# Order of the last setup matmuls that share the scan's PSUM bank

A Trainium2 kernel in raw Bass, reviewed for correctness before it was run.

## The reference

~~~python
import numpy as np
import jax
import jax.numpy as jnp
def _softmax(x, axis=-1):
    return jax.nn.softmax(x, axis=axis)
def _gelu(x):
    return jax.nn.gelu(x, approximate=True)
def _silu(x):
    return jax.nn.silu(x)
def _sigmoid(x):
    return jax.nn.sigmoid(x)
def _layernorm(x, axis=-1, eps=1e-05):
    m = jnp.mean(x, axis=axis, keepdims=True)
    v = jnp.var(x, axis=axis, keepdims=True)
    return (x - m) / jnp.sqrt(v + eps)
def _scatter_add(tgt, idx, src, axis=0):
    return tgt.at[idx].add(src)
def _segment_sum(src, seg, n):
    return jax.ops.segment_sum(src, seg, n)
kernel_name = 'mk_recurrent_d1_jaxref_r2_cd6356'
def setup_inputs(seed: int=0):
    np.random.seed(seed)
    _w = jnp.asarray
    def _L0_attn_setup():
        import jax, jax.numpy as jnp
        import numpy as np
        from jax.scipy.linalg import expm
        EPS = 1e-05
        def _layernorm(x, g, b):
            m = x.mean(-1, keepdims=True)
            v = ((x - m) ** 2).mean(-1, keepdims=True)
            return (x - m) / jnp.sqrt(v + EPS) * g + b
        H, S, K = (512, 64, 3)
        B, T = (4, 2048)
        key = jax.random.key(seed)
        ks = jax.random.split(key, 12)
        sc = 0.02
        inp = {'x': jax.random.normal(ks[0], (B, T, H), jnp.float32), 'A': -jnp.abs(jax.random.normal(ks[1], (S, S), jnp.float32) * sc), 'dt_A': jnp.asarray(0.1, jnp.float32), 'B_w': jax.random.normal(ks[2], (S, H), jnp.float32) * sc, 'B_b': jnp.zeros((S,), jnp.float32), 'C_w': jax.random.normal(ks[3], (S, H), jnp.float32) * sc, 'C_b': jnp.zeros((S,), jnp.float32), 'D_w': jax.random.normal(ks[4], (H, S), jnp.float32) * sc, 'D_b': jnp.zeros((H,), jnp.float32), 'conv_w': jax.random.normal(ks[5], (H, 1, K), jnp.float32) * sc, 'conv_b': jnp.zeros((H,), jnp.float32), 'gate_w': jax.random.normal(ks[6], (2 * H, H), jnp.float32) * sc, 'gate_b': jnp.zeros((2 * H,), jnp.float32), 'ln_in_g': jnp.ones((H,), jnp.float32), 'ln_in_b': jnp.zeros((H,), jnp.float32), 'ln_st_g': jnp.ones((S,), jnp.float32), 'ln_st_b': jnp.zeros((S,), jnp.float32)}
        return inp
    _L0_attn_in = _L0_attn_setup()
    def _L0_ffn_setup():
        import jax, jax.numpy as jnp
        import numpy as np
        key = jax.random.key(seed)
        k1, k2, k3, k4, k5 = jax.random.split(key, 5)
        d_in, d_out, r = (512, 512, 32)
        x = jax.random.normal(k1, (8, 4096, d_in), dtype=jnp.float32)
        W = jax.random.normal(k2, (d_out, d_in), dtype=jnp.float32) * (1.0 / np.sqrt(d_in))
        b = jax.random.normal(k3, (d_out,), dtype=jnp.float32) * 0.01
        V_r = jax.random.normal(k4, (d_in, r), dtype=jnp.float32) * (1.0 / np.sqrt(d_in))
        C = jax.random.normal(k5, (d_out, r), dtype=jnp.float32) * (1.0 / np.sqrt(r))
        return {'x': x, 'W': W, 'b': b, 'V_r': V_r, 'C': C}
    _L0_ffn_in = _L0_ffn_setup()
    _d = {'L0_attn_x': _L0_attn_in['x'], 'L0_attn_A': _L0_attn_in['A'], 'L0_attn_dt_A': _L0_attn_in['dt_A'], 'L0_attn_B_w': _L0_attn_in['B_w'], 'L0_attn_B_b': _L0_attn_in['B_b'], 'L0_attn_C_w': _L0_attn_in['C_w'], 'L0_attn_C_b': _L0_attn_in['C_b'], 'L0_attn_D_w': _L0_attn_in['D_w'], 'L0_attn_D_b': _L0_attn_in['D_b'], 'L0_attn_conv_w': _L0_attn_in['conv_w'], 'L0_attn_conv_b': _L0_attn_in['conv_b'], 'L0_attn_gate_w': _L0_attn_in['gate_w'], 'L0_attn_gate_b': _L0_attn_in['gate_b'], 'L0_attn_ln_in_g': _L0_attn_in['ln_in_g'], 'L0_attn_ln_in_b': _L0_attn_in['ln_in_b'], 'L0_attn_ln_st_g': _L0_attn_in['ln_st_g'], 'L0_attn_ln_st_b': _L0_attn_in['ln_st_b'], 'L0_ffn_W': _L0_ffn_in['W'], 'L0_ffn_b': _L0_ffn_in['b'], 'L0_ffn_V_r': _L0_ffn_in['V_r'], 'L0_ffn_C': _L0_ffn_in['C']}
    _x0 = _d['L0_attn_x']
    _d['L0_attn_x'] = jax.random.normal(jax.random.fold_in(jax.random.key(seed), 1), (8, 2048, 512), dtype=_x0.dtype)
    del _x0
    return _d
def reference(L0_attn_x, L0_attn_A, L0_attn_dt_A, L0_attn_B_w, L0_attn_B_b, L0_attn_C_w, L0_attn_C_b, L0_attn_D_w, L0_attn_D_b, L0_attn_conv_w, L0_attn_conv_b, L0_attn_gate_w, L0_attn_gate_b, L0_attn_ln_in_g, L0_attn_ln_in_b, L0_attn_ln_st_g, L0_attn_ln_st_b, L0_ffn_W, L0_ffn_b, L0_ffn_V_r, L0_ffn_C):
    def _L0_attn_ref(x, A, dt_A, B_w, B_b, C_w, C_b, D_w, D_b, conv_w, conv_b, gate_w, gate_b, ln_in_g, ln_in_b, ln_st_g, ln_st_b):
        import jax, jax.numpy as jnp
        import numpy as np
        from jax.scipy.linalg import expm
        EPS = 1e-05
        def _layernorm(x, g, b):
            m = x.mean(-1, keepdims=True)
            v = ((x - m) ** 2).mean(-1, keepdims=True)
            return (x - m) / jnp.sqrt(v + EPS) * g + b
        Bt, T, H = x.shape
        K = conv_w.shape[-1]
        pad = K // 2
        x_norm = _layernorm(x, ln_in_g, ln_in_b)
        xc = jnp.transpose(x_norm, (0, 2, 1))
        xc = jax.lax.conv_general_dilated(xc, conv_w, window_strides=(1,), padding=[(pad, pad)], dimension_numbers=('NCH', 'OIH', 'NCH'), feature_group_count=H)
        xc = xc + conv_b[None, :, None]
        x_norm = x_norm + jnp.transpose(xc, (0, 2, 1))
        gate_all = x_norm @ gate_w.T + gate_b
        gate, input_gate = (gate_all[..., :H], gate_all[..., H:])
        gate = jax.nn.sigmoid(gate)
        Bm = x_norm * jax.nn.sigmoid(input_gate) @ B_w.T + B_b
        Cm = x_norm @ C_w.T + C_b
        A_bar = expm(dt_A * A)
        def step(state, bc):
            b_t, c_t = bc
            s = state @ A_bar + b_t
            s = _layernorm(s, ln_st_g, ln_st_b)
            return (s, c_t * s)
        state0 = jnp.zeros((Bt, A.shape[0]), x.dtype)
        _, ys = jax.lax.scan(step, state0, (jnp.transpose(Bm, (1, 0, 2)), jnp.transpose(Cm, (1, 0, 2))))
        ssm = jnp.transpose(ys, (1, 0, 2))
        ssm = ssm @ D_w.T + D_b
        return ssm * gate
    def _L0_ffn_ref(x, W, b, V_r, C):
        import jax, jax.numpy as jnp
        import numpy as np
        base = jnp.einsum('bsd,od->bso', x, W) + b
        correction = jnp.einsum('bsr,or->bso', jnp.einsum('bsd,dr->bsr', x, V_r), C)
        return base + correction
    x = L0_attn_x
    xn = _layernorm(x, axis=-1)
    s = _L0_attn_ref(xn, L0_attn_A, L0_attn_dt_A, L0_attn_B_w, L0_attn_B_b, L0_attn_C_w, L0_attn_C_b, L0_attn_D_w, L0_attn_D_b, L0_attn_conv_w, L0_attn_conv_b, L0_attn_gate_w, L0_attn_gate_b, L0_attn_ln_in_g, L0_attn_ln_in_b, L0_attn_ln_st_g, L0_attn_ln_st_b)
    g = _silu(_L0_ffn_ref(xn, L0_ffn_W, L0_ffn_b, L0_ffn_V_r, L0_ffn_C))
    x = x + s * g
    return x
_drawn_inputs = setup_inputs
def setup_inputs(seed=0):
    import zlib
    import numpy as np
    out = dict(_drawn_inputs(seed))
    spreads = {'L0_attn_B_b': (0.0, 1.356),
     'L0_attn_C_b': (0.0, 0.482),
     'L0_attn_D_b': (0.0, 0.1),
     'L0_attn_conv_b': (0.0, 0.8),
     'L0_attn_gate_b': (0.0, 2.0),
     'L0_attn_ln_in_g': (1.0, 0.6),
     'L0_attn_ln_in_b': (0.0, 0.8),
     'L0_attn_ln_st_g': (1.0, 0.586),
     'L0_attn_ln_st_b': (0.0, 0.556)}
    factors = {'L0_attn_A': 64.0,
     'L0_attn_B_w': 3.975,
     'L0_attn_conv_w': 8.0,
     'L0_attn_gate_w': 3.423,
     'L0_ffn_b': 64.0}
    for name, (base, spread) in spreads.items():
        noise = np.random.default_rng([zlib.crc32(name.encode()), seed]).standard_normal(out[name].shape)
        drawn = base * np.exp(spread * noise) if base else spread * noise
        out[name] = jnp.asarray(drawn.astype(out[name].dtype))
    for name, factor in factors.items():
        out[name] = (out[name] * factor).astype(out[name].dtype)
    return out
~~~

## The kernel before

This version failed with a data race:

~~~text
PsumBankConflict: PSUM bank conflict (core 0): DVE READ(bank0) and the earlier PE WRITE(bank0) both use PSUM bank 0, partitions 0-31, and nothing orders them: the earlier instruction is PE instruction #135 and engine DVE is only synchronized with PE instructions through #134. Two engines may not access one 2048-byte PSUM bank within the same 32-partition quadrant at the same time, reads included and whether or not their bytes overlap (here partitions 0-7 on PE and 0-63 on DVE): the bank is one single-ported RAM per partition and the hardware does not arbitrate. On trn2 the NEFF runs to completion and NRT reports TRAINIUM_NC_ERROR_TYPE_PSUM_COLLISION (NRT_EXEC_COMPLETED_WITH_ERR, code 1004), a colliding read can return corrupted data and a colliding Activation or DVE write is mostly dropped; measured for every pairing of a PE write, an Activation read or write and a DVE read or write in one block, clean across quadrants and across banks. Order the two with a semaphore wait, or put them on different banks. (neuron-cc's scheduler fences such pairs, in a pass concourse does not run; Tile serializes the accesses to each PSUM bank.)
Prior Instruction I-6672 :  PE Matmult out=[dt.float32@bank0_set:[[512, 8], [1, 128]]] in=[dt.float32@Dcat_set+64:[[192, 64], [1, 128]], dt.float32@vT_set:[[8, 64], [1, 8]]] start_tensor_calc=True stop_tensor_calc=True tile_size=(64, 32) tile_position=(0, 0)  update:S[p_ready]++1
[cut]
~~~

Parts that the change does not touch are left out, as marked.

~~~python
from contextlib import ExitStack
import numpy as np
import concourse.bass as bass
from concourse import mybir
ALU = mybir.AluOpType
ACT = mybir.ActivationFunctionType
F32 = mybir.dt.float32
I32 = mybir.dt.int32
AX_X = mybir.AxisListType.X
P = 128
B = 8
T = 2048
H = 512
S = 64
R = 32
KH = H // P
CT = 64
NC = T // CT
TOK = B * CT
NJ = TOK // P
BJ = B // NJ
EPS = 1e-5
SQUARINGS = 20
WIDE = S + 1
TERMS = 12
NQ = 4
QT = CT // NQ
PAIRS = CT // 2
CR, CE, CD, CM, CM2, SLOT = 0, 1, 2, 2 + S, 2 + 2 * S, 2 + 3 * S
OUT = [f"out{j}" for j in range(NJ)]
D_IN = [f"d_in{q}" for q in range(NQ)]
W_IN = [f"w_in{q}" for q in range(NQ)]
VEC = ["ln_g", "ln_b", "conv_w0", "conv_w1", "conv_w2", "conv_b", "gate_b", "in_gate_b", "ffn_b"]
SMALL = {"A": (0, S), "AT": (S, S), "st_g": (2 * S, 1), "st_b": (2 * S + 1, 1), "C_b": (2 * S + 2, 1),
         "dt": (2 * S + 3, 1), "pow": (2 * S + 4, SQUARINGS), "inv": (2 * S + 4 + SQUARINGS, SQUARINGS)}
SMALL_W = 2 * S + 4 + 2 * SQUARINGS
T_USERS = [("z", k, "A") for k in range(KH)] + [("wr", 0, "C")] + [("x", k, "A") for k in range(KH)] \
    + [("o", j, "C") for j in range(NJ)] + [("d", h, "A") for h in range(2)]
M_USERS = [("ffn", m, "F") for m in range(KH)] + [("ssm", m, "C") for m in range(KH)] \
    + [("ig", m, "A") for m in range(KH)] + [("b", 0, "A")] + [("gate", m, "F") for m in range(KH)] \
    + [("c", 0, "A")]
PE_Z = (3, 3, 6, 6)
PE_FFN = (0, 1, 2, 4) + (5, 7, 8, 9) + tuple(range(10, 18))
PE_W = range(9, 13)
PE_X = (18, 18, 21, 21)
PE_SSM = (19, 20, 22, 23)
PE_IG = range(25, 41)
PE_O = range(30, 46)
PE_B = range(41, 45)
PE_GATE = range(45, 61)
PE_D = (46, 48, 50, 52)
PE_C = range(60, 64)
V_CONV = (7, 9, 10, 11, 13, 15, 19, 21)
V_SILU = (6, 8, 12, 14, 16, 18, 20, 22)
V_YS = 17
V_SG = (23, 25, 27, 29)
V_STATS = (32, 34, 36, 38, 40, 42, 44, 46)
V_AGGR = 48
V_XG = (31, 35, 39, 43)
V_ADD = (37, 41, 45, 47)
V_G = (51, 55, 59, 63)
POOL_LN = (49, 49, 50, 51, 52, 53, 54, 54, 55, 56, 57, 58, 59, 60, 60, 61)
PE_IG_FIRST = (19, 20, 22, 23) + (25, 26, 27, 28) + (30, 31, 32, 33) + (35, 36, 37, 38)
PE_GATE_LAST = (27, 28, 29, 31) + (32, 34, 35, 37) + (38, 40, 41, 43) + (44, 46, 47, 49)
V_G_LAST = (35, 39, 49, 53)
PE_WPRIME = (0, 1, 4, 5)
DVE_WPRIME = (1, 2, 5, 6)
PE_HALO = (2, 2, 3, 3)
DVE_EDGES = 6
PE_Z0 = (6, 6, 7, 7)
DVE_CONV = (8, 9, 10, 11)
# ... lines 72 to 75 left out
def build(nc, x, ident_d, gateT_d, WT_d, VT_d, CrT_d, BT_d, CwT_d, DT_d, vec_d, small_d, Bb_d, out):
    with ExitStack() as ctx:
        def sb(name, shape, dt=F32):
            return ctx.enter_context(nc.sbuf_tensor(name, shape, dt))
        def sem(name):
            return ctx.enter_context(nc.semaphore(name))
        ident = sb("ident", [P, P])
        gateT = sb("gateT", [P, KH, 2 * H])
        WT = sb("WT", [P, KH, H])
        BT = sb("BT", [P, KH, P])
        CwT = sb("CwT", [P, KH, P])
        DT = sb("DT", [P, H])
# ... lines 88 to 97 left out
        AC = sb("AC", [S, S])
        MT = sb("MT", [S, S])
        Dcat = sb("Dcat", [P, 3 * S])
        M3 = sb("M3", [S, S])
        Mscan = sb("Mscan", [P, 2, 2 * S])
        vT = sb("vT", [S, B])
        st_b_wide = sb("st_b_wide", [S, P])
        xa = sb("xa", [P, NJ, H])
# ... lines 106 to 116 left out
        G = [sb(f"G{p}", [P, KH, TOK]) for p in range(2)]
# ... lines 118 to 131 left out
        banks = [ctx.enter_context(nc.psum_tensor(f"bank{n}", [P, TOK], F32)) for n in range(8)]
        scanP = banks[0]
        tbank = {}
        for n, (what, k, _) in enumerate(T_USERS):
# ... lines 136 to 141 left out
        names = """held consts bt_in gate_in weights_in halo_in xa_in xc_in dve_cleared pool_cleared pe_setup dve_setup halo_zeroed xc_cleared m_in wprime_mm wprime_done bt_steps
            p_ready r_ready w_ready q_ready wT_ready rest_ready
            stats_done mv_done ln_done z_done zfill y_done halo_y t1_done conv_half xnorm_done xn_done xfill xnT_done
            ig_mm igs_done xg_done b_mm dT_done dfill dtok_done c_mm cT_done
# ... lines 146 to 196 left out
        def _(sp):
# ... lines 198 to 251 left out
            for h in range(2):
                sp.dma_start(Mscan[0:32, h, 0:S], Dcat[32 * h:32 * h + 32, 2 * S:]).then_inc(s["m_in"], 16)
                sp.dma_start(Mscan[0:32, h, S:], M3[32 * h:32 * h + 32, :]).then_inc(s["m_in"], 16)
            for q in range(NQ - 1):
# ... lines 256 to 280 left out
            with sp.Fori(1, NC // 2 - 1) as pair:
                i = sp.snap(2 * pair)
                iteration(i, "ASFC", True)
                iteration(i + 1, "ASFC", True)
            iteration(NC - 2, "AFC", False)
            iteration(NC - 1, "FC", False)
# ... lines 287 to 355 left out
        def _(act):
# ... lines 357 to 461 left out
            def iteration(i, p, parts):
                A, F, C = ("A" in parts), ("F" in parts), ("C" in parts)
# ... lines 464 to 515 left out
        def _(dve):
# ... lines 517 to 521 left out
            V = nc.vector
# ... lines 523 to 525 left out
            V.memset(Mscan[:], 0.0)
            V.memset(Dcat[:], 0.0)
            V.memset(BT[:], 0.0)
            V.memset(CwT[:], 0.0)
# ... lines 530 to 607 left out
            def even_step(i, t):
# ... lines 609 to 615 left out
                square_sum(i, t)
                wait_for(dve, "p_ready", PAIRS, i, t // 2 + 1)
                V.scalar_tensor_tensor(out=dw[0:B, t, CM:SLOT], in0=scanP[0:B, 0:2 * S], scalar=r,
                                       in1=dw[0:B, t, CM:SLOT], op0=ALU.mult, op1=ALU.add
                                       ).then_inc(s["rest_ready"], 1)
# ... lines 621 to 631 left out
            link(V.tensor_scalar(As[:].rearrange("p a b -> p (a b)"), small[:, 0:2 * S], sm("dt"), None, ALU.mult))
            link(V.tensor_reduce(absrow[:, 0:1], As[:, 0, :], AX_X, ALU.add, apply_absolute_value=True))
            dve.wait_ge(s["pe_setup"], 1)
            link(V.tensor_reduce(absrow[0:1, 1:2], scanP[0:1, 0:S], AX_X, ALU.max))
            dve.wait_ge(s["pe_setup"], 2)
            link(V.tensor_copy(absrow[:, 2:3], scanP[0:S, 0:1]))
            link(V.tensor_scalar(mask[:], sm("pow"), absrow[:, 2:3], None, ALU.is_lt))
            link(V.tensor_scalar(pick[:], mask[:], -1.0, 1.0, ALU.mult, ALU.add))
# ... lines 640 to 644 left out
            link(V.tensor_copy(XX[:, 0, :], ident[0:S, 0:S]))
            V.tensor_copy(Dcat[0:S, 0:S], ident[0:S, 0:S])
            assert done[0] == SETUP_SERIES
            for n in range(TERMS, 0, -1):
                dve.wait_ge(s["pe_setup"], 3 + TERMS - n)
                link(V.scalar_tensor_tensor(out=XX[:, 0, :], in0=scanP[0:S, 0:S], scalar=1.0 / n,
                                            in1=ident[0:S, 0:S], op0=ALU.mult, op1=ALU.add))
                for first, stage, src in ((2, 0, xc), (7, 1, xa)):
# ... lines 653 to 660 left out
            dve.wait_ge(s["pe_setup"], 3 + TERMS)
            link(V.tensor_copy(XX[:, 1, :], scanP[0:S, 0:S]))
            for n in range(SQUARINGS):
                dve.wait_ge(s["pe_setup"], 4 + TERMS + n)
                link(V.copy_predicated(XX[:].rearrange("p a b -> p (a b)"),
                                       mask[:, n:n + 1].bitcast(I32).to_broadcast([S, 2 * S]),
                                       scanP[0:S, 0:2 * S]))
                if n == 0:
                    aggregate(1)
# ... lines 670 to 703 left out
            link(V.tensor_scalar(AC[:], XX[:, 0, :], absrow[:, 6:7], None, ALU.add))
            link(V.tensor_scalar(Dcat[0:S, S:2 * S], AC[:], sm("st_g"), None, ALU.mult))
            link(V.tensor_scalar(st_b_wide[:], st_b_wide[:], sm("st_b"), None, ALU.mult))
            link(V.tensor_reduce(absrow[0:1, 7:8], Bb[:], AX_X, ALU.add))
            link(V.tensor_scalar(absrow[0:1, 7:8], absrow[0:1, 7:8], -1.0 / S, None, ALU.mult))
            link(V.tensor_scalar(Bb[:], Bb[:], absrow[0:1, 7:8], None, ALU.add))
            assert done[0] == SETUP_M
            for m in range(len(DVE_XG0), KH):
                gated_x(0, m, 0)
            dve.wait_ge(s["pe_setup"], SQ_END + 1)
            link(V.tensor_copy(dbias[0:S, :], scanP[0:S, 0:1]))
            link(V.tensor_copy(MT[:], scanP[0:S, S:2 * S]))
            link(V.tensor_copy(vT[:], scanP[0:S, 2 * S:2 * S + B]))
            dve.wait_ge(s["pool_cleared"], 3)
            link(V.tensor_copy(dw[0:B, CT - 1, CM:CM2], scanP[0:B, 3 * S:4 * S]))
            dve.wait_ge(s["pe_setup"], SQ_END + 2)
            link(V.tensor_copy(Dcat[0:S, 2 * S:], scanP[0:S, 4 * S:5 * S]))
            dve.wait_ge(s["pe_setup"], SQ_END + 3)
            link(V.tensor_copy(M3[:], scanP[0:S, 5 * S:6 * S]))
            assert done[0] == SETUP_END
            def iteration(i, p, parts):
                A, F, C = ("A" in parts), ("F" in parts), ("C" in parts)
                gate_at = V_G if A else V_G_LAST
                for t in range(CT):
                    if F:
                        (odd_step if t % 2 else even_step)(i, t)
                    if "S" in parts:
                        if t in V_STATS:
                            bn_stats(i + 3, *divmod(V_STATS.index(t), 2))
                        if t == V_AGGR:
                            aggregate(i + 3)
                    if A:
                        if t in V_CONV:
                            k, second = divmod(V_CONV.index(t), 2)
                            if second:
                                right_tap(i + 1, k, 1 - p)
                            else:
                                left_tap(i + 1, k)
                        if t in V_XG:
                            gated_x(i + 1, V_XG.index(t), 1 - p)
                    if F:
                        if t in V_SILU:
                            silu(i, *divmod(V_SILU.index(t), 2), p)
                        if t in gate_at:
                            whole_gate(i, gate_at.index(t), p)
                    if C:
                        if t == V_YS:
                            state_times_c(i - 1, 1 - p)
                        if t in V_SG:
                            gated_ssm(i - 1, V_SG.index(t), 1 - p)
                        if t in V_ADD:
                            add_x(i - 1, V_ADD.index(t))
            iteration(0, 0, "ASF")
            iteration(1, 1, "ASFC")
            with dve.Fori(1, NC // 2 - 1) as pair:
                i = dve.snap(2 * pair)
                iteration(i, 0, "ASFC")
                iteration(i + 1, 1, "ASFC")
            iteration(NC - 2, 0, "AFC")
            iteration(NC - 1, 1, "FC")
            iteration(NC, 0, "C")
        @block.tensor
        def _(pe):
            mm = nc.tensor.matmul
            tp = nc.tensor.transpose
            def fill_z(c, k, i, middle):
                wait_for(pe, "z_done", NJ, c + 1, NJ)
                wait_bank(pe, T_USERS, "z", k, i, middle)
                for j in range(NJ):
                    ins = tp(tbank["z", k][:, P * j:P * j + P], z[:, j, P * k:P * k + P], ident[:])
                ins.then_inc(s["zfill"], 1)
            def fill_x(c, k, i, middle):
                wait_for(pe, "xn_done", NJ, c, NJ)
                wait_bank(pe, T_USERS, "x", k, i, middle)
                for j in range(NJ):
                    ins = tp(tbank["x", k][:, P * j:P * j + P], z[:, j, P * k:P * k + P], ident[:])
                ins.then_inc(s["xfill"], 1)
            def fill_w(c, j, i, middle):
                if j == 0:
                    wait_for(pe, "wr_done", NQ, c, NQ)
                    wait_bank(pe, T_USERS, "wr", 0, i, middle)
                    hold(pe)
                ins = tp(tbank["wr", 0][:, P * j:P * j + P], wr[:, j, :], ident[:])
                if j == NJ - 1:
                    ins.then_inc(s["wrfill"], 1)
            def fill_o(c, j, m, i, middle):
                if m == 0:
                    wait_for(pe, "sg_done", KH, c, KH)
                    wait_bank(pe, T_USERS, "o", j, i, middle)
                ins = tp(tbank["o", j][:, P * m:P * m + P], sgT[:, m, P * j:P * j + P], ident[:])
                if m == KH - 1:
                    ins.then_inc(s["ofill"], 1)
            def fill_d(c, q, i, middle):
                if q == 0:
                    wait_for(pe, "dT_done", 1, c, 1)
                if q % 2 == 0:
                    wait_bank(pe, T_USERS, "d", q // 2, i, middle)
                    hold(pe)
                ins = mm(tbank["d", q // 2][:, 3 * S * (q % 2):3 * S * (q % 2 + 1)],
                         dT[:, P * q:P * q + P], Dcat[:],
                         start=True, stop=True)
                if q % 2:
                    ins.then_inc(s["dfill"], 1)
            def ffn(c, m, k, i, middle):
                if k == 0:
                    wait_for(pe, "xnT_done", KH, c, KH)
                    wait_bank(pe, M_USERS, "ffn", m, i, middle)
                ins = mm(mbank["ffn", m][:], WT[:, k, P * m:P * m + P], xnT[:, k, :],
                         start=(k == 0), stop=(k == KH - 1))
                if k == KH - 1:
                    ins.then_inc(s["ffn_mm"], 1)
            def gate(c, m, k, p, i, middle):
                if k == 0:
                    wait_bank(pe, M_USERS, "gate", m, i, middle)
                ins = mm(mbank["gate", m][:], gateT[:, k, P * m:P * m + P], xnorm[p][:, k, :],
                         start=(k == 0), stop=(k == KH - 1))
                if k == KH - 1:
                    ins.then_inc(s["gate_mm"], 1)
            def in_gate(c, m, k, p, i, middle):
                if k == 0:
                    wait_for(pe, "xnorm_done", KH, c, KH)
                    wait_bank(pe, M_USERS, "ig", m, i, middle)
                ins = mm(mbank["ig", m][:], gateT[:, k, H + P * m:H + P * m + P], xnorm[p][:, k, :],
                         start=(k == 0), stop=(k == KH - 1))
                if k == KH - 1:
                    ins.then_inc(s["ig_mm"], 1)
            def b_proj(c, k, i, middle):
                if k == 0:
                    wait_bank(pe, M_USERS, "b", 0, i, middle)
                wait_for(pe, "xg_done", KH, c, k + 1)
                ins = mm(mbank["b", 0][:], BT[:, k, :], xg[:, k, :], start=(k == 0), stop=(k == KH - 1))
                if k == KH - 1:
                    ins.then_inc(s["b_mm"], 1)
            def c_proj(c, k, p, i, middle):
                if k == 0:
                    wait_bank(pe, M_USERS, "c", 0, i, middle)
                ins = mm(mbank["c", 0][:], CwT[:, k, :], xnorm[p][:, k, :],
                         start=(k == 0), stop=(k == KH - 1))
                if k == KH - 1:
                    ins.then_inc(s["c_mm"], 1)
            def ssm(c, m, i, middle):
                if m == 0:
                    wait_for(pe, "ys_done", 1, c, 1)
                wait_bank(pe, M_USERS, "ssm", m, i, middle)
                mm(mbank["ssm", m][:], DT[:, P * m:P * m + P], ys[:],
                   start=True, stop=True).then_inc(s["ssm_mm"], 1)
            def look_ahead(i, u):
                wait_for(pe, "wT_ready", PAIRS, i, u + 1)
                hold(pe)
                mm(scanP[0:WIDE, 0:2 * S], wT[:, 0:WIDE], Mscan[:, 0, :], start=True, stop=False)
                mm(scanP[0:WIDE, 0:2 * S], wT[:, 32:32 + WIDE], Mscan[:, 1, :], start=False, stop=True
                   ).then_inc(s["p_ready"], 1)
            pe.wait_ge(s["consts"], 16 * 4)
            pe.wait_ge(s["dve_setup"], SETUP_VEC + 2)
            tp(scanP[0:1, 0:S], absrow[:, 0:1], ident[0:S, 0:S]).then_inc(s["pe_setup"], 1)
            pe.wait_ge(s["dve_setup"], SETUP_VEC + 3)
            mm(scanP[0:S, 0:1], ones[0:1, 0:S], absrow[0:1, 1:2], start=True, stop=True
               ).then_inc(s["pe_setup"], 1)
            for n in range(TERMS):
                pe.wait_ge(s["dve_setup"], SETUP_SERIES + n)
                mm(scanP[0:S, 0:S], As[:, 1, :], XX[:, 0, :], start=True, stop=True
                   ).then_inc(s["pe_setup"], 1)
            pe.wait_ge(s["dve_setup"], SETUP_SERIES + TERMS)
            tp(scanP[0:S, 0:S], XX[:, 0, :], ident[0:S, 0:S]).then_inc(s["pe_setup"], 1)
            for n in range(SQUARINGS):
                pe.wait_ge(s["dve_setup"], SETUP_SERIES + TERMS + 1 + n)
                mm(scanP[0:S, 0:S], XX[:, 1, :], XX[:, 0, :], start=True, stop=True)
                mm(scanP[0:S, S:2 * S], XX[:, 0, :], XX[:, 1, :], start=True, stop=True
                   ).then_inc(s["pe_setup"], 1)
                for k in range(KH):
                    if PE_HALO[k] == n:
                        fill_z(-1, k, -2, False)
                    if PE_Z0[k] == n:
                        fill_z(0, k, -1, False)
                if n in PE_WPRIME:
                    k = PE_WPRIME.index(n)
                    pe.wait_ge(s["weights_in"], 16 * 3)
                    if k >= 2:
                        pe.wait_ge(s["wprime_done"], k - 1)
                    mm(wbank[k][:], VT[:, P * k:P * k + P], CrT[:], start=True, stop=True
                       ).then_inc(s["wprime_mm"], 1)
                if n == PE_IG0[0]:
                    pe.wait_ge(s["gate_in"], 16 * 3)
                for piece, at in enumerate(PE_IG0):
                    if at == n:
                        in_gate(0, *divmod(piece, KH), 0, -1, False)
                for k in range(KH):
                    if PE_X0[k] == n:
                        fill_x(0, k, -1, False)
            for piece in range(len(PE_IG0), KH * KH):
                in_gate(0, *divmod(piece, KH), 0, -1, False)
            pe.wait_ge(s["bt_steps"], 3)
            for k in range(KH - 1):
                b_proj(0, k, -1, False)
            pe.wait_ge(s["dve_setup"], SETUP_M)
            M, M2 = Dcat[0:S, S:2 * S], Dcat[0:S, 2 * S:3 * S]
            mm(scanP[0:S, 0:1], AC[:], sm("st_b"), start=True, stop=False)
            mm(scanP[0:S, 0:1], Bb[:], ones[0:1, 0:1], start=False, stop=True)
            tp(scanP[0:S, S:2 * S], M, ident[0:S, 0:S])
            mm(scanP[0:S, 2 * S:2 * S + B], AC[:], st_b_wide[:, 0:B], start=True, stop=True)
            mm(scanP[0:B, 3 * S:4 * S], st_b_wide[:, 0:B], AC[:], start=True, stop=True).then_inc(s["pe_setup"], 1)
            b_proj(0, KH - 1, -1, False)
            pe.wait_ge(s["dve_setup"], SETUP_M + 4)
            mm(scanP[0:S, 4 * S:5 * S], MT[:], M, start=True, stop=True).then_inc(s["pe_setup"], 1)
            pe.wait_ge(s["dve_setup"], SETUP_M + 5)
            mm(scanP[0:S, 5 * S:6 * S], MT[:], M2, start=True, stop=True).then_inc(s["pe_setup"], 1)
            mm(scanP[0:B, 0:2 * S], vT[:], Dcat[0:S, S:], start=True, stop=True).then_inc(s["p_ready"], 1)
            for q in range(NQ):
                fill_d(0, q, -1, False)
            for k in range(KH):
                c_proj(0, k, 0, -1, False)
            pe.wait_ge(s["wprime_done"], KH)
            pe.wait_ge(s["m_in"], 64)
            def iteration(i, p, parts, middle):
                A, F, C = ("A" in parts), ("F" in parts), ("C" in parts)
                gate_at = PE_GATE if A else PE_GATE_LAST
                in_gate_at = PE_IG if C else PE_IG_FIRST
                for t in range(CT):
                    if F:
                        if t > 0 and t % 2 == 0:
                            look_ahead(i, t // 2 - 1)
                        if t == 0 and (middle or i > 0):
                            look_ahead(i - 1, PAIRS - 1)
                        if t in PE_FFN:
                            ffn(i, *divmod(PE_FFN.index(t), KH), i, middle)
                    if C:
                        if t in PE_W:
                            fill_w(i - 1, PE_W.index(t), i, middle)
                        if t in PE_SSM:
                            ssm(i - 1, PE_SSM.index(t), i, middle)
                    if A:
                        for k in range(KH):
                            if PE_Z[k] == t:
                                fill_z(i + 1, k, i, middle)
                            if PE_X[k] == t:
                                fill_x(i + 1, k, i, middle)
                    if F and t in gate_at:
                        m, k = divmod(gate_at.index(t), KH)
                        gate(i, m, k, p, i, middle)
                    if C and t in PE_O:
                        fill_o(i - 1, *divmod(PE_O.index(t), KH), i, middle)
                    if A:
                        if t in in_gate_at:
                            in_gate(i + 1, *divmod(in_gate_at.index(t), KH), 1 - p, i, middle)
                        if t in PE_B:
                            b_proj(i + 1, PE_B.index(t), i, middle)
                        if t in PE_D:
                            fill_d(i + 1, PE_D.index(t), i, middle)
                        if t in PE_C:
                            c_proj(i + 1, PE_C.index(t), 1 - p, i, middle)
            iteration(0, 0, "ASF", False)
            iteration(1, 1, "ASFC", False)
            with pe.Fori(1, NC // 2 - 1) as pair:
                i = pe.snap(2 * pair)
                iteration(i, 0, "ASFC", True)
                iteration(i + 1, 1, "ASFC", True)
            iteration(NC - 2, 0, "AFC", False)
            iteration(NC - 1, 1, "FC", False)
            iteration(NC, 0, "C", False)
LN_OPS = 16
SETUP_VEC = 1
SETUP_SERIES = SETUP_VEC + 11
SETUP_M = SETUP_SERIES + TERMS + 1 + SQUARINGS + 8
SETUP_END = SETUP_M + 6
SQ_END = 3 + TERMS + SQUARINGS
def kernel(**inputs):
    import concourse.bacc as _bacc
    from concourse.bass_utils import run_bass_kernel_spmd as _run
    a = {k: np.asarray(v) for k, v in inputs.items()}
    at = {k[len("L0_attn_"):]: v for k, v in a.items() if k.startswith("L0_attn_")}
    blocks = lambda v: v.reshape(KH, P).T
    conv = at["conv_w"].reshape(H, 3)
    parts = {"ln_g": at["ln_in_g"], "ln_b": at["ln_in_b"], "conv_w0": conv[:, 0], "conv_w1": conv[:, 1],
             "conv_w2": conv[:, 2], "conv_b": at["conv_b"], "gate_b": at["gate_b"][:H],
             "in_gate_b": at["gate_b"][H:], "ffn_b": a["L0_ffn_b"]}
    vec = np.stack([blocks(parts[n]) for n in VEC], axis=1)
    powers = np.float32(2.0) ** np.arange(SQUARINGS, dtype=np.float32)
    halves = np.float32(0.5) ** np.arange(1, SQUARINGS + 1, dtype=np.float32)
    small = np.concatenate([
        at["A"], at["A"].T, at["ln_st_g"][:, None], at["ln_st_b"][:, None], at["C_b"][:, None],
        np.broadcast_to(at["dt_A"].reshape(1, 1), (S, 1)),
        np.broadcast_to(powers, (S, SQUARINGS)), np.broadcast_to(halves, (S, SQUARINGS))], axis=1)
    arrays = {
        "x": at["x"], "ident": np.eye(P, dtype=np.float32), "gateT": at["gate_w"].T, "WT": a["L0_ffn_W"].T,
        "VT": a["L0_ffn_V_r"].T, "CrT": a["L0_ffn_C"].T, "BT": at["B_w"].T, "CwT": at["C_w"].T,
        "DT": np.concatenate([at["D_w"].T, at["D_b"][None, :]]), "vec": vec, "small": small, "Bb": at["B_b"].reshape(1, S),
    }
    nc = _bacc.Bacc("TRN2", target_bir_lowering=False, num_devices=1)
    held, args = {}, []
    for name, v in arrays.items():
        v = np.ascontiguousarray(v)
        held[f"in_{name}"] = v
        args.append(nc.dram_tensor(f"in_{name}", v.shape, mybir.dt.from_np(v.dtype), kind="ExternalInput").ap())
    out = nc.dram_tensor("out_0", (B, T, H), F32, kind="ExternalOutput").ap()
    build(nc, *args, out)
    r = _run(nc, [held], core_ids=[0])
    return r.results[0]["out_0"]
~~~

## The change

The recurrence is run two steps at a time: the tensor engine multiplies the current vector by M² and M³ while the normaliser is worked out. Setup builds M, M² and M³ through one PSUM bank, and one extra product, `vT` against `[M, M2]`, stands in for the look-ahead before step 0. The change issues this seed product before the M³ product. The semaphore step that releases the vector engine to copy M³ then comes after every setup write to the bank.

~~~diff
--- before.py
+++ after.py
@@ -905,10 +905,10 @@
             b_proj(0, KH - 1, -1, False)
             pe.wait_ge(s["dve_setup"], SETUP_M + 4)
             mm(scanP[0:S, 4 * S:5 * S], MT[:], M, start=True, stop=True).then_inc(s["pe_setup"], 1)
             pe.wait_ge(s["dve_setup"], SETUP_M + 5)
+            mm(scanP[0:B, 0:2 * S], vT[:], Dcat[0:S, S:], start=True, stop=True).then_inc(s["p_ready"], 1)
             mm(scanP[0:S, 5 * S:6 * S], MT[:], M2, start=True, stop=True).then_inc(s["pe_setup"], 1)
-            mm(scanP[0:B, 0:2 * S], vT[:], Dcat[0:S, S:], start=True, stop=True).then_inc(s["p_ready"], 1)
             for q in range(NQ):
                 fill_d(0, q, -1, False)
             for k in range(KH):
                 c_proj(0, k, 0, -1, False)
~~~

## The check

The check is the build for the chip, then a run in the instruction-level simulator with its race detector on. The run must end, and the outputs must be finite and agree with the reference within bounds. The ways it can end:

A. it passes
B. a data race: two accesses to the same memory (SBUF, PSUM or DRAM) that nothing orders, a PSUM bank conflict among them
C. a semaphore race: a wait that different increments can meet, or an increment or clear that is not ordered with a wait and can change what the wait sees
D. deadlock or hang: instructions wait on each other for ever, whether the build finds the cycle, the simulator stops, or the run times out
E. NaN or inf turns up in an output or on the way
F. wrong values: finite, but they differ from the reference by more than the check allows
G. a read of memory that was never written or still holds another tile's data, or an access out of bounds
H. the build refuses the kernel: no space, an operand or instruction that the hardware rules do not allow, or a check of the builder such as low-precision accumulation
I. the chip stops the program with an error

## The review, before the run

**Bank 0 (`scanP`), setup tail.** PE writes it. DVE is the only reader in the code shown.

The old conflict had a plain cause. DVE copied M3 after `dve.wait_ge(s["pe_setup"], SQ_END + 3)`, while the seed matmul was issued after the matmul that gives that increment. In the new order:

- PE waits for `SETUP_M + 5`. The DVE links after `SETUP_M` are dbias 1, MT 2, vT 3, dw 4, M2 into `Dcat` 5 and M3 6. At 5, DVE has finished its read of columns 4S:5S, and its next bank-0 read sits behind `SQ_END + 3`.
- The seed matmul writes `scanP[0:B, 0:2 * S]`. It reads `vT` (link 3) and `Dcat[0:S, S:]`, whose M half precedes `SETUP_M` and whose M2 half is link 5. All are covered by the wait.
- The M3 matmul writes columns 5S:6S and increments `pe_setup`. Matmuls complete in program order, so `SQ_END + 3` covers the seed write as well.
- The next PE write to bank 0 is `look_ahead(0, 0)` at t = 2. It waits for `wT_ready`, which should come from DVE's step work, after both the M3 copy and the t = 0 read. The increment itself is not shown.

**Accumulation bits.** The M3 matmul's `start=True` clears the bank's bits in quadrants 0 and 1 while the seed result is still unread. As the Trainium skill's PSUM page says, only bits are cleared, not data. The seed group is closed and nothing accumulates on it. The squarings and the five-part setup group already place closed groups side by side like this. The next writer, `look_ahead`, starts afresh.

**Overlap of columns.** 0:128 and 320:384 are disjoint, and 6S = 384 fits the 512 columns.

**`p_ready`.** It is incremented once in setup and once per `look_ahead`. Step t of chunk i waits through `wait_for(dve, "p_ready", PAIRS, i, t // 2 + 1)`.

- Chunk 0, t = 0 needs 1, which setup gives.
- Chunk 0, t = 2 needs 2, and `look_ahead(0, 0)` supplies the second.
- Chunk 1, t = 0 needs 33, which is 1 + 31 in chunk 0 plus `look_ahead(0, 31)` at the head of chunk 1.

The sole visible waiter is DVE, already past `SQ_END + 3`, so the earlier increment releases nothing early.

**`pe_setup` and deadlock.** The number and order of `pe_setup` increments are unchanged. Link 5 needs only `SQ_END + 2`, which precedes PE's wait. Link 6 needs the M3 matmul, which has no further wait. No cycle arises.

**`Mscan` and `m_in`.** Four DMAs of 16 make 64, matching `pe.wait_ge(s["m_in"], 64)`. SP's wait before reading `Dcat` and `M3` is not shown. The DVE link count it would use has not moved.

**Algebra of the seed.** With w₋₁M = v stored in `dw[0:B, CT - 1, CM:CM2]` and an initial multiplier of −1 (its setting is not shown), the seed must be `[vM, vM2]`. `vT.T @ Dcat[0:S, S:]` gives exactly that. Reordering does not alter any operand or value.

**Steady state of bank 0.** DVE's even-step read comes after `p_ready`. PE's next write comes after `wT_ready`, expected from the following odd step. The two halves of `look_ahead` use `start=True` then `start=False` over identical rows and columns, so accumulation is right. DVE's next write to `wT` should follow a `p_ready` wait that covers both matmuls.

**Least trusted.** The main loop deserves the least trust. The old version stopped in setup, so that failure says nothing about the pair scheme beyond it. The bodies of `odd_step`, `square_sum`, `hold` and `wait_bank`, and the fill of all 128 rows of `wT` that `wT[:, 32:32 + WIDE]` reads, are not shown. A second ordering gap there would appear only now. Nothing visible points to one.

Chances: A 0.66, B 0.14, C 0.03, D 0.04, E 0.03, F 0.05, G 0.03, H 0.01, I 0.01.

Forecast: A

## The result

The version deadlocked.

~~~text
DeadlockException: Deadlock detected!
simulate(): machine quiescent with 19 timeline(s) still parked — deadlock:
  core 0 I-119: parked on SemWait { wait: SyncWait { sync_type: semaphore, id: 119, ant_name: Some("r_ready"), wait_mode: sem_ge_imm, wait_value: Some(32), wait_reg: None }, receive_overhead_ns: 0 }
  core 0 I-2242: parked on SemWait { wait: SyncWait { sync_type: semaphore, id: 135, ant_name: Some("xfill"), wait_mode: sem_ge_imm, wait_value: Some(7), wait_reg: None }, receive_overhead_ns: 4 }
  core 0 I-3259: parked on SemWait { wait: SyncWait { sync_type: semaphore, id: 118, ant_name: Some("p_ready"), wait_mode: sem_ge_imm, wait_value: Some(11), wait_reg: None }, receive_overhead_ns: 7 }
  core 0 I-3261: parked on DeviceAcquire { device: Engine { engine: DVE, component: WAIT_STAGE }, role: OTHER, parts: DeviceParts { mask: 65535, mode: 0 } }
  core 0 I-3263: parked on DeviceAcquire { device: Engine { engine: DVE, component: WAIT_STAGE }, role: OTHER, parts: DeviceParts { mask: 65535, mode: 0 } }
  core 0 I-6786: parked on SemWait { wait: SyncWait { sync_type: semaphore, id: 133, ant_name: Some("xnorm_done"), wait_mode: sem_ge_imm, wait_value: Some(8), wait_reg: None }, receive_overhead_ns: 12 }
  core 0 I-837: parked on SemWait { wait: SyncWait { sync_type: semaphore, id: 121, ant_name: Some("q_ready"), wait_mode: sem_ge_imm, wait_value: Some(22), wait_reg: None }, receive_overhead_ns: 35 }
  core 0 I-839: parked on DeviceAcquire { device: Engine { engine: Pool, component: WAIT_STAGE }, role: OTHER, parts: DeviceParts { mask: 65535, mode: 0 } }
  core 0 I-841: parked on DeviceAcquire { device: Engine { engine: Pool, component: WAIT_STAGE }, role: OTHER, parts: DeviceParts { mask: 65535, mode: 0 } }
  core 0 I-843: parked on DeviceAcquire { device: Engine { engine: Pool, component: WAIT_STAGE }, role: OTHER, parts: DeviceParts { mask: 65535, mode: 0 } }
  core 0 I-845: parked on DeviceAcquire { device: Engine { engine: Pool, component: WAIT_STAGE }, role: OTHER, parts: DeviceParts { mask: 65535, mode: 0 } }
  core 0 I-847: parked on DeviceAcquire { device: Engine { engine: Pool, component: WAIT_STAGE }, role: OTHER, parts: DeviceParts { mask: 65535, mode: 0 } }
  core 0 I-849: parked on DeviceAcquire { device: Engine { engine: Pool, component: WAIT_STAGE }, role: OTHER, parts: DeviceParts { mask: 65535, mode: 0 } }
  core 0 I-851: parked on DeviceAcquire { device: Engine { engine: Pool, component: WAIT_STAGE }, role: OTHER, parts: DeviceParts { mask: 65535, mode: 0 } }
[cut]
~~~

## The repair

A later version passed the same check. Against the failing version:

~~~diff
--- before.py
+++ after.py
@@ -54,21 +54,20 @@
 V_SILU = (6, 8, 12, 14, 16, 18, 20, 22)
 V_YS = 17
 V_SG = (23, 25, 27, 29)
 V_STATS = (32, 34, 36, 38, 40, 42, 44, 46)
 V_AGGR = 48
 V_XG = (31, 35, 39, 43)
 V_ADD = (37, 41, 45, 47)
 V_G = (51, 55, 59, 63)
 POOL_LN = (49, 49, 50, 51, 52, 53, 54, 54, 55, 56, 57, 58, 59, 60, 60, 61)
-PE_IG_FIRST = (19, 20, 22, 23) + (25, 26, 27, 28) + (30, 31, 32, 33) + (35, 36, 37, 38)
-PE_GATE_LAST = (27, 28, 29, 31) + (32, 34, 35, 37) + (38, 40, 41, 43) + (44, 46, 47, 49)
-V_G_LAST = (35, 39, 49, 53)
+PE_GATE_LAST = range(30, 46)
+V_G_LAST = (39, 43, 49, 53)
 PE_WPRIME = (0, 1, 4, 5)
 DVE_WPRIME = (1, 2, 5, 6)
 PE_HALO = (2, 2, 3, 3)
 DVE_EDGES = 6
 PE_Z0 = (6, 6, 7, 7)
 DVE_CONV = (8, 9, 10, 11)
 PE_IG0 = (12, 13, 14, 15, 16, 16, 17, 17, 18, 18, 19, 19)
 PE_X0 = (16, 16, 18, 18)
 DVE_XG0 = (17, 19)
@@ -911,19 +910,18 @@
             for q in range(NQ):
                 fill_d(0, q, -1, False)
             for k in range(KH):
                 c_proj(0, k, 0, -1, False)
             pe.wait_ge(s["wprime_done"], KH)
             pe.wait_ge(s["m_in"], 64)
             def iteration(i, p, parts, middle):
                 A, F, C = ("A" in parts), ("F" in parts), ("C" in parts)
                 gate_at = PE_GATE if A else PE_GATE_LAST
-                in_gate_at = PE_IG if C else PE_IG_FIRST
                 for t in range(CT):
                     if F:
                         if t > 0 and t % 2 == 0:
                             look_ahead(i, t // 2 - 1)
                         if t == 0 and (middle or i > 0):
                             look_ahead(i - 1, PAIRS - 1)
                         if t in PE_FFN:
                             ffn(i, *divmod(PE_FFN.index(t), KH), i, middle)
                     if C:
@@ -937,20 +935,20 @@
                                 fill_z(i + 1, k, i, middle)
                             if PE_X[k] == t:
                                 fill_x(i + 1, k, i, middle)
                     if F and t in gate_at:
                         m, k = divmod(gate_at.index(t), KH)
                         gate(i, m, k, p, i, middle)
                     if C and t in PE_O:
                         fill_o(i - 1, *divmod(PE_O.index(t), KH), i, middle)
                     if A:
-                        if t in in_gate_at:
-                            in_gate(i + 1, *divmod(in_gate_at.index(t), KH), 1 - p, i, middle)
+                        if t in PE_IG:
+                            in_gate(i + 1, *divmod(PE_IG.index(t), KH), 1 - p, i, middle)
                         if t in PE_B:
                             b_proj(i + 1, PE_B.index(t), i, middle)
                         if t in PE_D:
                             fill_d(i + 1, PE_D.index(t), i, middle)
                         if t in PE_C:
                             c_proj(i + 1, PE_C.index(t), 1 - p, i, middle)
             iteration(0, 0, "ASF", False)
             iteration(1, 1, "ASFC", False)
             with pe.Fori(1, NC // 2 - 1) as pair:
~~~

## Which parts matter

Each of these was run through the same check:

- only the part of the repair at lines 946 to 947 (from `if t in in_gate_at:`) of the failing version: deadlocked, as before
- the repair without its part at lines 63 to 65 (from `PE_IG_FIRST = (19, 20, 22, 23) + (25, 26, 27, 28) + (30, 31, 32, 33) +`) of the failing version: deadlocked, as before

## Why

The reordered setup matmuls did not cause this. The run gets past them into chunk 0 and stops at a mismatch between the PE and DVE schedule tables.

**Where each engine stands.** `iteration(0, 0, "ASF", False)` has no C part, so PE takes `in_gate_at = PE_IG_FIRST`, whose first slot is 19. At t = 19 PE enters `in_gate(1, 0, 0, ...)`, whose first line is `wait_for(pe, "xnorm_done", KH, c, KH)`. With c = 1 that is 4·1 + 4 = 8, the value at which I-6786 is parked.

DVE's convolution work for chunk 1 follows `V_CONV = (7, 9, 10, 11, 13, 15, 19, 21)`. The `right_tap` calls fall at t = 9, 11, 15 and 21. Its body is not shown. If it increments `xnorm_done` once per call, as its `1 - p` argument and the count suggest, the value is 7 after t = 15 and 8 only after t = 21.

To reach 21, DVE must pass `even_step` at t = 20, which waits for `t // 2 + 1` = 11 on `p_ready`. Setup gave 1 and `look_ahead` at t = 2, 4, ..., 18 gave 9, in all 10. The eleventh comes from `look_ahead(0, 9)`, at the top of PE's t = 20. I-3259 is parked on exactly `p_ready` 11.

In code order, PE waits at 19 for a DVE event at 21. DVE waits at 20 for a PE event at 20, behind PE's own wait. That is the cycle.

The `xfill` wait for 7 agrees. Setup made 4 fills, PE's t = 18 made 2, and the seventh is at t = 21. The `q_ready` and `r_ready` waits look like followers of the halted scan, but their code is not shown.

**The repair.** Replacing `in_gate_at` by `PE_IG = range(25, 41)` makes PE's first input-gate wait come at t = 25. By then PE has issued the look-aheads for t = 20, 22 and 24, so DVE can pass 21. This removes the cycle itself. Deleting the `in_gate_at` assignment only removes dead code.

Both partial runs keep this cure but leave the old `PE_GATE_LAST` and `V_G_LAST`, so in effect they are the same kernel. Both still deadlock, so lines 63 to 65 are needed too, apparently for another hang.

In the code shown these tables are used only where F runs without A, in `iteration(NC - 1, ..., "FC")`. There the old table starts `gate` 0 at PE t = 27. Its `wait_bank`, whose body is not shown, presumably waits for an earlier user of the bank. If the M users rotate over three banks, `ssm` 3 and `gate` 0 (positions 7 and 13) share one.

The last `V_SG` slot, where DVE reads `ssm` 3, is t = 29. DVE would need PE's look-ahead at t = 28, behind the wait at 27: the same cycle. The new table starts at 30, just past 29. Under the same rotation `ssm` 3 at 23 and `PE_IG` at 25 meet their DVE slots exactly, which supports it, but the bank mapping is left out.

**Not settled.** No message is printed for the partial runs, so where they stopped is inferred. `V_G_LAST` was not tried apart from `PE_GATE_LAST`; it may only follow the new gate times. The last-chunk tables alone, with `PE_IG_FIRST` kept, were not run; by the count above they would still hang in chunk 0.

## On a chip

Yes. These are ordinary semaphore waits on two in-order instruction streams, and neither can be met, so PE and DVE would stop for good and the execute would time out. This rests on the code's order and on the Trainium skill's page on debugging hangs, which lists an unsatisfiable set of semaphore waits as a cause; no chip run is shown.

## The review in hindsight

The review was right about the changed lines, and right that the main loop deserved the least trust. It then closed that loop too soon: "Nothing visible points to one." It also wrote "No cycle arises" only for `pe_setup`.

For `p_ready` it counted totals at t = 0 and t = 2 and at the head of chunk 1. That assumes PE reaches every `look_ahead` slot. It did not ask what PE waits for between two slots.

The printed tables pointed to the fault. `PE_IG_FIRST` begins at 19, `in_gate` waits there for all four `xnorm_done` of chunk 1, and `V_CONV` ends at 21. Between them lies DVE's wait at t = 20 on PE's t = 20. The body of `right_tap` is left out, but its slots and its `1 - p` argument make it the obvious source.

The same comparison of `PE_GATE_LAST` (first slot 27) with `V_SG` (last slot 29) would have raised a question about the last chunk, though the bank mapping needed to answer it is left out. Deadlock got 0.04. The old version had stopped in setup, so that failure showed nothing about whether the scan's PE and DVE waits in the main loop can be met.

## What to carry to other kernels

When two in-order engines exchange a token every few steps, a wait placed at step t on one may only need work that the other can reach with the tokens issued before that wait; matching totals do not show this. Compare each producer slot table with its consumer table, and do it for the special first and last iterations apart, since they may use their own tables. When a fix moves a kernel past its first failure, check the code behind that point as if it were new. One cured cycle may hide another: here the input-gate change alone still deadlocked.
